# A change to a kernel

A Trainium2 kernel in raw Bass. Each change is traced through the code before it is run; then its result is given, and at the end why.

## The inputs

From the reference program:

~~~python
kernel_name = 'mk_gnn_preln_d4_gnn_r8_e9ac5d'
~~~

The reference program's inputs, by name, type and shape:

~~~text
x: float32 [12500, 64]
src: int32 [212500]
dst: int32 [212500]
edge_attr_16: float32 [212500, 16]
edge_weight: float32 [212500]
L0_gnn_W_l: float32 [64, 64]
L0_gnn_W_r: float32 [64, 64]
L0_gnn_att: float32 [64]
L0_gnn_bias: float32 [64]
L2_gnn_Wq: float32 [144, 64]
L2_gnn_bq: float32 [64]
L2_gnn_W0: float32 [144, 64]
L2_gnn_b0: float32 [64]
L2_gnn_g0: float32 [64]
L2_gnn_beta0: float32 [64]
L2_gnn_W1: float32 [64, 64]
L2_gnn_b1: float32 [64]
L2_gnn_g1: float32 [64]
L2_gnn_beta1: float32 [64]
L2_gnn_Wf: float32 [64, 1]
L2_gnn_bf: float32 [1]
L3_gnn_W_self: float32 [64, 64]
L3_gnn_b_self: float32 [64]
L3_gnn_W_neigh: float32 [64, 64]
L3_gnn_b_neigh: float32 [64]
~~~

## The kernel

This version passes the check below. Parts that the changes do not touch are left out, as marked.

~~~python
from contextlib import ExitStack
from collections import namedtuple
import numpy as np
import concourse.bass as bass
from concourse import mybir
P = 128
D = 64
F32 = mybir.dt.float32
BF16 = mybir.dt.bfloat16
I32 = mybir.dt.int32
U32 = mybir.dt.uint32
U8 = mybir.dt.uint8
# ... lines 13 to 15 left out
ds = bass.ds
EA = 16
G = 4
R = 8
CH = 3
SC = 3
RECD = 2 + EA
RECS = 3
NEG = -(2.0 ** 100)
EPS_NODE = 1e-5
EPS_MLP = 1e-6
DST, SRC = 0, 1
class Sizes:
    def __init__(self, n, e):
# ... lines 30 to 32 left out
        self.NBK = -(-(self.NB + 1) // G) * G
        self.PADKEY = self.NB * P
        self.C = -(-(e + P) // (P * CH * SC * 2)) * (CH * SC * 2)
        self.EP = self.C * P
        self.STEPS = -(-(e // P + self.NB) // (G * R)) * (G * R)
# ... lines 38 to 44 stand in the diff
    return namedtuple("Named", values.keys())(*values.values())
def after(eng, sem, value, alone=False):
    if not (isinstance(value, int) and value <= 0):
        eng.wait_ge(sem, value)
        if alone:
            eng.nop(nofuse=True)
class Links:
    def __init__(self, eng, sem, per):
        self.eng, self.sem, self.per = eng, sem, per
    def run(self, n):
        self.start, self.n = n * self.per, 0
    def __call__(self, ins):
        self.n += 1
        ins.then_inc(self.sem, 1)
        self.eng.wait_ge(self.sem, self.start + self.n)
    def end(self):
        assert self.n == self.per, self.n
# ... lines 62 to 64 left out
    return ap.unsqueeze(2).broadcast_to([P, ap.shape[1], d])
def rows_of(ap, m):
    return ap.unsqueeze(1).broadcast_to([P, m, ap.shape[1]])
class Group:
# ... lines 69 to 80 stand in the diff
        turn(t // R, t % R)
    with eng.Fori(lead, z.NIT) as it:
        for j in range(R):
            turn(it, j)
    for t in range(z.NG, z.NG + lag_max):
        turn(t // R, t % R)
def counted(eng, n, body):
# ... lines 88 to 100 stand in the diff
        (k.beta1[:], io.beta1.partition_broadcast(P)), (k.wf[:], io.Wf.partition_broadcast(P)),
        (k.wfb[:], io.bf.partition_broadcast(P)),
        (k.w3[:, 0, :], io.W_selfT), (k.w3[:, 1, :], io.W_neighT),
        (k.b3[:], io.b_self.partition_broadcast(P)), (k.b3n[:], io.b_neigh.partition_broadcast(P)),
    ]
    s = k.csem
    with nc.Block() as block:
        @block.sync
        def _(sp):
            for out, src in loads:
                sp.dma_start(out, src).then_inc(s.consts, 16)
# ... lines 112 to 119 stand in the diff
            pool.iota(k.iota[:], [[1, P]], base=0, channel_multiplier=0,
                      allow_small_or_imprecise_dtypes=True).then_inc(s.iota, 1)
            pool.iota(k.pidx[:], [[0, 1]], base=0, channel_multiplier=1,
                      allow_small_or_imprecise_dtypes=True).then_inc(s.iota, 1)
        @block.vector
        def _(v):
            link = Links(v, s.clink, 13)
            link.run(0)
            v.memset(k.wqe4[:], 0.0).then_inc(s.wqe_clear, 1)
            v.wait_ge(s.iota, 2)
# ... lines 130 to 139 left out
            v.tensor_scalar(k.w1g[:], k.w1[:], k.g0[:], None, ALU.mult).then_inc(s.weights_scaled, 1)
# ... lines 141 to 154 left out
        def _(pe):
# ... lines 156 to 158 left out
            pe.matmul(k.bank[2][0:D, 0:1], k.centre[:], k.wfcol[:], start=True, stop=True).then_inc(s.products, 1)
def norm_vector(v, k, z, link, s, n):
# ... lines 161 to 165 left out
    v.tensor_scalar(k.nstat[:, 2, :], k.nstat[:, 1, :], 1.0 / D, EPS_NODE, ALU.mult, ALU.add).then_inc(s.nvar_done, 1)
    v.wait_ge(s.nsqrt_done, n + 1)
    link(v.reciprocal(k.nstat[:, 1, :], k.nstat[:, 0, :]))
    link(v.scalar_tensor_tensor(k.hbuf, k.hbuf, 0.0, over_features(k.nstat[:, 1, :]), ALU.max, ALU.mult))
def norm_scalar(a, k, s, n):
    a.wait_ge(s.nvar_done, n + 1)
    a.activation(k.nstat[:, 0, :], k.nstat[:, 2, :], ACT.Sqrt).then_inc(s.nsqrt_done, 1)
def rank_edges(v, k, z, key, n):
    s, cc = k.s1, z.C // CH
    rank_link = s.rank_link[key]
    link = Links(v, rank_link, 13 + (2 if key == DST else 0) + 2 * z.SJ + z.NBUCK + CH * 3 * z.NBUCK)
# ... lines 177 to 180 left out
    first = link.start + link.n
    with v.Fori(0, z.NBUCK) as b:
        v.tensor_scalar(k.same[:], k.hi[:], k.iota[:, ds(b, 1)], None, ALU.is_equal, ALU.add,
                        accum_out=k.cnt[:, ds(b, 1)]).then_inc(rank_link, 1)
        v.wait_ge(rank_link, first + b + 1)
    link.n += z.NBUCK
    v.tensor_copy(k.cnt2[:], k.cnt[:]).then_inc(s.counted, 1)
# ... lines 188 to 203 left out
    last = z.NB - 1
# ... lines 205 to 211 left out
    v.scalar_tensor_tensor(k.off2[:], k.step_no[:], float(P), k.off[:], ALU.mult, ALU.add).then_inc(s.off_sum, 1)
# ... lines 213 to 217 left out
    v.tensor_scalar(k.blk128[:], k.blk[:], float(P), None, ALU.mult).then_inc(s.tables_done, 1)
    for part in range(CH):
        cols = slice(part * cc, (part + 1) * cc)
        at = link.start + link.n
        with v.Fori(0, z.NBUCK) as b:
            v.tensor_scalar(k.same[:, 0:cc], k.hi[:, cols], k.iota[:, ds(b, 1)], None, ALU.is_equal).then_inc(rank_link, 1)
# ... lines 224 to 228 left out
            v.copy_predicated(o.pos_int[:, cols], k.same[:, 0:cc], k.run[:]).then_inc(rank_link, 1)
# ... lines 230 to 233 left out
def sort_and_project(nc, io, z, k):
    s, NG25 = k.s1, z.NBK // G
    units = z.C // SC
    with nc.Block() as block:
        @block.sync
        def _(sp):
            sp.dma_start(k.x[:], io.x.rearrange("(b p) d -> p b d", p=P)).then_inc(s.x_loaded, 16)
            sp.dma_start(k.order[DST].key_int[:], io.dst.rearrange("(p c) -> p c", p=P)).then_inc(s.dst_loaded, 16)
            sp.dma_start(k.order[SRC].key_int[:], io.src.rearrange("(p c) -> p c", p=P)).then_inc(s.src_loaded, 16)
            sp.dma_start(k.w, io.w.rearrange("(p c) -> p c", p=P)).then_inc(s.w_loaded, 16)
            def tables_to_dram(n, key):
# ... lines 245 to 248 left out
                sp.dma_start(k.offs[key], k.off_dram[key].partition_broadcast(1)).then_inc(s.tables_in, 16)
                sp.dma_start(k.blks[key][:, 1:P * z.SJ + 1], k.blk_dram[key].partition_broadcast(1)).then_inc(s.tables_in, 16)
# ... lines 251 to 254 left out
            def load_attr(it, half):
                u = 2 * it + half
                after(sp, s.staged, u - 1)
                sp.dma_start(k.attr_in[:, half], attr[:, ds(u * SC, SC), :]).then_inc(s.attr_loaded[half], 16)
# ... lines 259 to 267 left out
        def _(a):
            norm_scalar(a, k, s, 0)
            a.wait_ge(s.norm_done, 1)
            def project(i):
                a.activation(k.hs[:], k.hbuf[:, ds(i * G, G), :], ACT.Copy).then_inc(s.hs_done, 1)
                a.wait_ge(s.hsT_done, i + 1)
                a.activation(k.hTn[:], k.bank[6][0:D, :], ACT.Copy).then_inc(s.hT_done, 1)
# ... lines 275 to 277 left out
                a.activation(k.tab[:, ds(i * G, G), 0:D], pr[:, :, D:2 * D], ACT.Copy).then_inc(s.xl_done, 1)
            with a.Fori(0, NG25) as i:
                project(i)
            def stage(key, n, it, half):
# ... lines 282 to 286 left out
                if key == DST:
                    a.wait_ge(s.attr_loaded[half], 16 * (it + 1))
# ... lines 289 to 293 left out
                a.activation(k.pos_st[:, half], o.pos_int[:, cols], ACT.Copy).then_inc(s.staged, 1)
# ... lines 295 to 308 left out
        def _(pe):
            def project(i):
# ... lines 311 to 314 left out
                pe.wait_ge(s.hT_done, i + 1)
# ... lines 316 to 321 left out
            def count_sums(n):
                pe.wait_ge(s.counted, n + 1)
                pe.matmul(k.bank[0][:, 0:z.NBUCK], k.before[:], k.cnt2[:], start=True, stop=True)
                pe.matmul(k.bank[1][:, 0:z.NBUCK], k.ones[:], k.cnt2[:], start=True, stop=True).then_inc(s.count_sums, 1)
# ... lines 326 to 329 left out
        def _(v):
# ... lines 331 to 334 left out
            v.tensor_copy(k.pidx2[:], k.pidx[:]).then_inc(s.norm_done, 1)
# ... lines 336 to 348 left out
        def _(pool):
            pool.iota(k.step_no[:], [[1, z.SJ]], base=0, channel_multiplier=z.SJ,
                      allow_small_or_imprecise_dtypes=True).then_inc(s.step_no_done, 1)
            def scatter(key, it, half, n):
                u = 2 * it + half
                dram, width = (k.recd_dram, RECD) if key == DST else (k.recs_dram, RECS)
                after(pool, s.staged, n * units + u + 1, alone=True)
                for c in range(SC):
                    pool.indirect_dma_start(
                        dram, bass.IndirectOffsetOnAxis(ap=k.pos_st[:, half, c:c + 1].bitcast(U32), axis=0),
                        k.rec[:, half, c, 0:width], None).then_inc(s.scattered[half], 16)
            for n, key in ((0, DST), (1, SRC)):
                with pool.Fori(0, units // 2) as it:
                    for half in range(2):
                        scatter(key, it, half, n)
            for half in range(2):
# ... lines 365 to 382 stand in the diff
        @block.sync
        def _(sp):
            sp.dma_start(k.b128[:], k.b128_dram[DST].partition_broadcast(P)).then_inc(s.table_in, 16)
            def load_windows(g):
                after(sp, s.s_done, g.c - R + 1)
                for i in range(G):
                    off = sp.value_load(k.offs[DST][0:1, ds(g.n * G + i, 1)], min_val=0, max_val=z.E)
                    sp.dma_start(k.win[:, g.at, i, :], k.recd_dram[ds(off, P), :]).then_inc(s.win_loaded[g.at], 16)
            pipelined(sp, z, layer, [(0, load_windows)])
        @block.gpsimd
        def _(pool):
            def gather(g):
                after(pool, s.s_done, g.c - R + 1, alone=True)
# ... lines 396 to 402 stand in the diff
        @block.scalar
# ... lines 404 to 455 stand in the diff
                after(pe, s.hotT_done, g.c, alone=True)
# ... lines 457 to 508 stand in the diff
            start(v.tensor_scalar(k.fresh[:, 1:z.STEPS], k.fresh[:, 1:z.STEPS], NEG, None, ALU.mult))
            start(v.memset(k.fresh[:, 0:1], NEG))
            start(v.memset(k.peak[:, 0:1], NEG))
            def one_hots(g):
# ... lines 513 to 521 left out
            def logits(g):
                after(v, s.relu_done, g.c + 1)
                v.scalar_tensor_tensor(k.tmp[:], z_p(g.two), 0.2, k.tmp[:], ALU.mult, ALU.add).then_inc(s.lr_done, 1)
                after(v, s.lr_done, g.c + 1)
                t = k.tmp[:].rearrange("p (g d) -> p g d", g=G)
# ... lines 527 to 537 stand in the diff
                link(v.tensor_tensor_scan(now, fresh, k.ms[:, g.two], k.peak[:, ds(g.n * G, 1)], ALU.add, ALU.max))
                link(v.tensor_tensor(k.dp[:], before, fresh, ALU.add))
                v.tensor_tensor(k.dd[:, g.two, 0], k.dp[:], now, ALU.subtract)
# ... lines 541 to 546 stand in the diff
                after(v, s.s_done, g.c + 1)
                v.tensor_tensor(k.ts[:], sum_p, over_features(k.cc[:, g.two, 1], D + 1), ALU.mult).then_inc(s.ts_done, 1)
                b = [v.value_load(k.blks[DST][0:1, ds(g.n * G + i, 1)], min_val=0, max_val=z.NB - 1) for i in range(G + 1)]
                nodes = [k.acc[:, ds(x, 1), :].rearrange("p a d -> p (a d)") for x in b]
                after(v, s.ts_done, g.c + 1)
                for i in range(G):
# ... lines 553 to 574 stand in the diff
            sp.dma_start(k.b128[:], k.b128_dram[SRC].partition_broadcast(P)).then_inc(s.table_in, 16)
            def load_windows(g):
                after(sp, s.w_sum, g.c - R + 1)
                for i in range(G):
                    off = sp.value_load(k.offs[SRC][0:1, ds(g.n * G + i, 1)], min_val=0, max_val=z.E)
                    sp.dma_start(k.win[:, g.at, i, 0:RECS], k.recs_dram[ds(off, P), :]).then_inc(s.win_loaded[g.at], 16)
            pipelined(sp, z, layer, [(0, load_windows)])
        @block.gpsimd
        def _(pool):
            def gather(g):
                after(pool, s.w_sum, g.c - R + 1, alone=True)
                after(pool, s.win_loaded[g.at], loaded(g), alone=True)
                for i in range(G):
# ... lines 588 to 590 left out
                    ).then_inc(s.gathered[g.at], 16)
            pipelined(pool, z, layer, [(0, gather)])
        @block.tensor
        def _(pe):
            def sums(g):
                after(pe, s.w_hot, g.c + 1, alone=True)
# ... lines 597 to 603 stand in the diff
        @block.vector
        def _(v):
            v.wait_ge(s.table_in, 16 * (layer + 1))
            def weigh(g):
                after(v, s.win_loaded[g.at], loaded(g))
                v.tensor_tensor(k.lo[:, g.two], k.win[:, g.at, :, 1], k.b128[:, ds(g.n * G, G)],
                                ALU.subtract).then_inc(s.w_lo, 1)
# ... lines 611 to 617 stand in the diff
                after(v, s.w_sum, g.c + 1)
                for i in range(G):
                    b = v.value_load(k.blks[SRC][0:1, ds(g.n * G + i + 1, 1)], min_val=0, max_val=z.NB - 1)
                    node = k.acc[:, ds(b, 1), 0:D].rearrange("p a d -> p (a d)")
                    v.tensor_tensor(node, node, sum_p(g)[:, i, :], ALU.add).then_inc(s.w_acc1, 1)
# ... lines 623 to 630 stand in the diff
    after(pe, s.h0_done, m + 1, alone=True)
    after(pe, s.hT_done[0], m, alone=True)
# ... lines 633 to 679 stand in the diff
        last = v.scalar_tensor_tensor(k.t1[:, g, :], k.bank[5][:, g * P:g * P + D], k.rstd[:, 0, g:g + 1], k.w1b[:],
                                      ALU.mult, ALU.add)
    last.then_inc(s.t_done, 1)
def mlp_h1(a, k, m):
    s = k.s
    after(a, s.t_done, m + 1)
    after(a, s.hT_p_done[1], m)
    a.activation(k.h1[:], k.t1[:], ACT.Relu).then_inc(s.h1_done, 1)
def mlp_turn1(pe, k, m):
    s = k.s
    after(pe, s.h1_done, m + 1, alone=True)
    after(pe, s.hT_done[1], m, alone=True)
# ... lines 692 to 706 stand in the diff
    last.then_inc(s.second_done, 1)
def second_p(k):
    return k.bank[7][:, 0:G * (D + 1)].rearrange("p (g d) -> p g d", g=G)
# ... lines 710 to 720 stand in the diff
    v.tensor_scalar(out, k.dot[:], k.wfb[:], 0.0, ALU.add, ALU.max).then_inc(s.logit_done, 1)
def close_layer(nc, z, k, layer, table):
    s, n = k.s, layer
    with nc.Block() as block:
        @block.vector
        def _(v):
            link = Links(v, s.close_link[layer], {0: 10, 1: 1, 2: 10}[layer] + 6)
            link.run(0)
            if layer != 1:
                v.memset(k.top[:], NEG).then_inc(s.top_set, 1)
                v.wait_ge(s.top_set, layer // 2 + 1)
                with v.Fori(0, z.NB) as b:
                    at = v.value_load(k.lasts[0:1, ds(b, 1)], min_val=0, max_val=z.STEPS)
                    v.tensor_scalar(k.top[:, ds(b, 1)], k.peak[:, ds(at, 1)], 0.0, None, ALU.add).then_inc(s.top_done, 1)
                v.wait_ge(s.top_done, z.NB * (layer // 2 + 1))
# ... lines 736 to 738 left out
                v.wait_ge(s.self_exp, layer // 2 + 1)
                c0, c1 = k.nstat[:, 0, :], k.nstat[:, 1, :]
                tmp, sums = k.tab[:, :, 0:D], k.acc[:, :, 0:D]
                link(v.tensor_tensor(k.acc[:], k.acc[:], over_features(c0, D + 1), ALU.mult))
                link(v.tensor_tensor(k.acc[:, :, D], k.acc[:, :, D], c1, ALU.add))
                v.wait_ge(s.own_in, 16 * (layer // 2 + 1))
# ... lines 745 to 757 left out
            v.memset(k.acc[:], 0.0).then_inc(s.norm_done, 1)
        @block.scalar
        def _(a):
            if layer != 1:
                a.wait_ge(s.self_diff, layer // 2 + 1)
                a.activation(k.nstat[:, 0:2, :], k.nstat[:, 0:2, :], ACT.Exp).then_inc(s.self_exp, 1)
            norm_scalar(a, k, s, n)
        @block.sync
        def _(sp):
            if layer != 1:
                own = k.xl_dram if layer == 0 else k.q_dram
                sp.dma_start(k.hbuf, own.rearrange("(b p) d -> p b d", p=P)).then_inc(s.own_in, 16)
            if table is not None:
                sp.wait_ge(s.norm_done, n + 1)
                sp.dma_start(table.rearrange("(b p) d -> p b d", p=P), k.hbuf).then_inc(s.h_out, 16)
                sp.wait_ge(s.h_out, 16 if layer == 0 else 32)
def mlp_nodes(nc, z, k):
# ... lines 775 to 781 stand in the diff
        @block.scalar
        def _(a):
            def group(i):
                a.activation(k.hs[:], k.hbuf[:, ds(i * G, G), :], ACT.Copy).then_inc(s.hs_done, 1)
                a.wait_ge(s.hsT_done, i + 1)
                a.activation(k.hTn[:], bank[3][0:D, :], ACT.Copy).then_inc(s.hTn_done, 1)
                a.wait_ge(s.ab_done, i + 1)
                after(a, s.a_out, 16 * i)
# ... lines 790 to 811 stand in the diff
        @block.tensor
        def _(pe):
            def group(i):
                after(pe, s.hs_done, i + 1, alone=True)
# ... lines 816 to 824 left out
                mlp_turn0(pe, k, 0, i)
                mlp_first(pe, k, i)
                mlp_turn1(pe, k, i)
                mlp_second(pe, k, i)
# ... lines 829 to 834 stand in the diff
                v.tensor_tensor(b_st, grouped(1), rows_of(k.bq0[:], G), ALU.add).then_inc(s.b_done, 1)
# ... lines 836 to 844 stand in the diff
    s, groups = k.s, z.NBK // G
    full = z.N // P
    with nc.Block() as block:
        @block.scalar
        def _(a):
            a.wait_ge(s.own_in, 48)
            def group(i):
                for part, src in ((0, k.hbuf), (1, k.acc)):
                    n = 2 * i + part
                    a.activation(k.hs[:], src[:, ds(i * G, G), 0:D], ACT.Copy).then_inc(s.l_hs, 1)
                    a.wait_ge(s.l_hsT, n + 1)
                    a.activation(k.hTn[:], k.bank[6][0:D, :], ACT.Copy).then_inc(s.l_hT, 1)
# ... lines 857 to 859 left out
        def _(pe):
            def group(i):
# ... lines 862 to 875 left out
        def _(v):
            link = Links(v, s.l_link, 2)
            def group(i):
# ... lines 879 to 887 left out
        def _(sp):
            sp.dma_start(k.hbuf, k.h3_dram.rearrange("(b p) d -> p b d", p=P)).then_inc(s.own_in, 16)
            sp.wait_ge(s.l_x, groups)
            sp.dma_start(io.out[0:full * P, :].rearrange("(b p) d -> p b d", p=P), k.x[:, 0:full, :]).then_inc(s.out_done, 16)
            rest = z.N - full * P
            if rest:
                sp.dma_start(io.out[full * P:z.N, :], k.x[0:rest, full, :]).then_inc(s.out_done, 16)
            sp.wait_ge(s.out_done, 32 if rest else 16)
def build(nc, io, n, e):
    z = Sizes(n, e)
# ... lines 898 to 903 stand in the diff
            return out
        def sem(name):
            return top.enter_context(nc.semaphore(name))
        def sb(name, shape, dt=F32, ctx=top):
            return ctx.enter_context(nc.sbuf_tensor(name, shape, dt))
# ... lines 909 to 919 left out
        k.b128_dram = [dram(f"b128{o}_dram", (P * z.SJ,), BF16) for o in "ds"]
        k.x = sb("x", [P, NBK, D])
        k.tab = sb("tab", [P, NBK, 2 * D])
        k.acc = sb("acc", [P, NBK, D + 1])
# ... lines 924 to 933 stand in the diff
        k.peak = sb("peak", [P, z.STEPS + 1])
        k.lasts = sb("lasts", [1, NBUCK], I32)
        k.steps = sb("steps", [4, P * z.SJ + 1], I32)
        k.offs = [k.steps[2 * o:2 * o + 1, 0:P * z.SJ] for o in (DST, SRC)]
        k.blks = [k.steps[2 * o + 1:2 * o + 2, :] for o in (DST, SRC)]
        k.ident = sb("ident", [P, P])
        k.identb = sb("identb", [P, P], BF16)
        k.iota = sb("iota", [P, P])
# ... lines 942 to 946 left out
        k.wqa = sb("wqa", [D, 2 * D])
        k.wqb = sb("wqb", [D, 2 * D])
        k.wqe4 = sb("wqe4", [G * RECD, G, 2 * D])
        k.iotab = sb("iotab", [P, P], BF16)
        k.bq0 = sb("bq0", [P, 2 * D])
# ... lines 952 to 959 left out
        k.bank = [top.enter_context(nc.psum_tensor(f"bank{i}", [P, 512], F32)) for i in range(8)]
        with ExitStack() as early:
# ... lines 962 to 972 left out
            k.before = sb("before", [P, P], ctx=early)
            k.ones = sb("ones", [P, P], ctx=early)
            k.csem = named(**{m: sem(m) for m in ("consts", "iota", "clink", "weights_scaled", "products", "wqe_clear", "wqe_in")})
# ... lines 976 to 978 left out
                pos_int=sb(f"pos_int{o}", [P, C], I32, early)) for o in "ds"]
# ... lines 980 to 982 left out
            k.run = sb("run", [P, C // CH], I32, early)
# ... lines 984 to 995 left out
            k.s1 = named(
                rank_link=[sem("rank_link_dst"), sem("rank_link_src")],
                ranked=[sem("ranked_dst"), sem("ranked_src")], tables_out=[sem("tables_out_dst"), sem("tables_out_src")],
                attr_loaded=[sem("attr_loaded0"), sem("attr_loaded1")], scattered=[sem("scattered0"), sem("scattered1")],
                **{m: sem("first_" + m) for m in (
                    "counted", "count_sums", "off_sum", "tables_done", "tables_in", "x_loaded", "dst_loaded",
                    "src_loaded", "w_loaded", "xl_done", "xl_out", "staged", "norm_done", "hs_done", "hsT_done", "hT_done",
# ... lines 1003 to 1011 stand in the diff
        k.tmp = sb("tmp", [P, G * D])
        k.ms = sb("ms", [P, 2, G])
        k.nme = sb("nme", [P, 2, G])
        k.dp = sb("dp", [P, G])
# ... lines 1016 to 1018 left out
        k.atT = sb("atT", [G * RECD, P])
        k.h0 = sb("h0", [P, 2, G, D])
        k.hT = sb("hT", [D, 2, G * P])
        k.sq = sb("sq", [P, 2, G, D])
# ... lines 1023 to 1041 stand in the diff
        close_layer(nc, z, k, 0, k.h1_dram)
        sum_edges(nc, z, k, 1, k.h1_dram)
        close_layer(nc, z, k, 1, None)
        mlp_nodes(nc, z, k)
# ... lines 1046 to 1049 left out
def kernel(**inputs):
# ... lines 1051 to 1074 left out
    for name, value in laid.items():
        value = _np.ascontiguousarray(value)
# ... lines 1077 to 1079 left out
    tensors["out"] = nc.dram_tensor("out", (n, D), F32, kind="ExternalOutput").ap()
    io = named(**tensors)
# ... lines 1082 to 1084 left out
~~~

## The check

Each version is built for the chip and then run in the instruction-level simulator with its race detector on. The run must end, and the outputs must be finite and agree with the reference within bounds. A version can fail by a data race, a semaphore race, a deadlock, NaN or inf, wrong values, a read of memory that it has not written, or a refusal by the build. The simulator fills memory that was never written with NaN and refuses most reads of bytes that still belong to an earlier tile.

## Change 1, to the kernel above

~~~diff
--- before.py
+++ after.py
@@ -38,7 +38,7 @@
         self.NG = self.STEPS // G
         self.NIT = self.NG // R
         self.SJ = -(-self.STEPS // P)
-        assert self.NIT >= 3 and self.STEPS >= self.C
+        assert self.NIT >= 4 and self.STEPS >= self.C
 class Place:
     pass
 def named(**values):
@@ -69,12 +69,12 @@
     def __init__(self, n, c, at, use):
         self.n, self.c, self.at, self.two, self.use = n, c, at, at % 2, use
 def pipelined(eng, z, layer, stages):
-    lag_max = max(lag for lag, _ in stages)
-    lead = max(-(-lag_max // R), 1)
+    lag_max = max(lag for lag, *_ in stages)
+    lead = 1 + -(-lag_max // R)
     def turn(it, j):
-        for lag, what in stages:
+        for lag, what, *more in stages:
             n = R * it + (j - lag)
-            if isinstance(n, int) and not 0 <= n < z.NG:
+            if isinstance(n, int) and not 0 <= n < z.NG + sum(more):
                 continue
             what(Group(n, (layer // 2) * z.NG + n, (j - lag) % R, layer * z.NIT + it + (j - lag) // R + 1))
     for t in range(lead * R):
@@ -88,13 +88,18 @@
     body(0)
     with eng.Fori(1, n) as i:
         body(i)
+def twice_counted(eng, n, body):
+    body(0)
+    body(1)
+    with eng.Fori(2, n) as i:
+        body(i)
 def load_constants(nc, io, z, k):
     loads = [
         (k.attw[:], io.att.partition_broadcast(P)), (k.bias0[:], io.bias.partition_broadcast(P)),
         (k.wlr[:, 0:D], io.W_l), (k.wlr[:, D:2 * D], io.W_r),
-        (k.wqa[:, 0:D], io.Wq[0:D, :]), (k.wqa[:, D:2 * D], io.W0[0:D, :]),
-        (k.wqb[:, 0:D], io.Wq[D:2 * D, :]), (k.wqb[:, D:2 * D], io.W0[D:2 * D, :]),
-        (k.bq0[:, 0:D], io.bq.partition_broadcast(P)), (k.bq0[:, D:2 * D], io.b0.partition_broadcast(P)),
+        (k.wqa[:, 0:D], io.W0[0:D, :]), (k.wqa[:, D:2 * D], io.Wq[0:D, :]),
+        (k.wqb[:, 0:D], io.W0[D:2 * D, :]), (k.wqb[:, D:2 * D], io.Wq[D:2 * D, :]),
+        (k.bq0[:, 0:D], io.b0.partition_broadcast(P)), (k.bq0[:, D:2 * D], io.bq.partition_broadcast(P)),
         (k.w1[:], io.W1), (k.g0[:], io.g0), (k.beta0[:], io.beta0),
         (k.w1b[:], io.b1.partition_broadcast(P)), (k.g1[:], io.g1.rearrange("(p a) -> p a", a=1)),
         (k.wfcol[:], io.Wf.rearrange("(p a) -> p a", a=1)),
@@ -112,8 +117,8 @@
             sp.wait_ge(s.wqe_clear, 1)
             for g in range(G):
                 at = slice(g * RECD + 2, (g + 1) * RECD)
-                sp.dma_start(k.wqe4[at, g, 0:D], io.Wq[2 * D:2 * D + EA, :]).then_inc(s.wqe_in, 16)
-                sp.dma_start(k.wqe4[at, g, D:2 * D], io.W0[2 * D:2 * D + EA, :]).then_inc(s.wqe_in, 16)
+                sp.dma_start(k.wqe4[at, g, D:2 * D], io.Wq[2 * D:2 * D + EA, :]).then_inc(s.wqe_in, 16)
+                sp.dma_start(k.wqe4[at, g, 0:D], io.W0[2 * D:2 * D + EA, :]).then_inc(s.wqe_in, 16)
             sp.wait_ge(s.wqe_in, 32 * G)
         @block.gpsimd
         def _(pool):
@@ -365,18 +370,17 @@
                 pool.wait_ge(s.scattered[half], 16 * SC * units)
 def softmax_edges(nc, z, k, layer):
     s, bank, mlp = k.s, k.bank, layer == 2
-    first = z.NBK // G
+    first = k.first
     e_done, e0 = (s.logit_done, first) if mlp else (s.e_done, 0)
     table, width = (k.a2_dram, 2 * D) if mlp else (k.xl_dram, D)
-    late = 4 if mlp else 2
-    value = k.val if mlp else k.rows
+    columns = slice(2 * D - width, 2 * D)
     negT_p = bank[1].bitcast(BF16)[:, 0:G * P].rearrange("p (g n) -> p g n", g=G)
     atT_p = bank[1][0:G * RECD, 3 * P:4 * P]
     mx_p = bank[2].rearrange("p (g n) -> p g n", g=G)
     sum_p = bank[3][:, 0:G * (D + 1)].rearrange("p (g d) -> p g d", g=G)
-    me_p = bank[3][:, 2 * P + 64:2 * P + 64 + G]
+    me_p = (bank[3] if mlp else bank[4])[:, 3 * P:3 * P + G]
     def z_p(two):
-        return bank[0][:, 0:G * width] if mlp else bank[0][:, two * G * D:(two + 1) * G * D]
+        return bank[0 if mlp else 5 + two][:, 0:G * width]
     def loaded(g):
         return 16 * G * g.use
     with nc.Block() as block:
@@ -396,7 +400,7 @@
                 after(pool, s.win_loaded[g.at], loaded(g), alone=True)
                 for i in range(G):
                     pool.indirect_dma_start(
-                        k.rows[:, g.at, i, 0:width], None, table,
+                        k.rows[:, g.at, i, columns], None, table,
                         bass.IndirectOffsetOnAxis(ap=k.win[:, g.at, i, 0:1].bitcast(U32), axis=0)
                     ).then_inc(s.gathered[g.at], 16)
             pipelined(pool, z, layer, [(0, gather)])
@@ -404,52 +408,51 @@
         def _(a):
             def mask_logits(g):
                 after(a, e_done, e0 + g.n + 1)
-                after(a, s.ehT_done, g.c - 1)
-                for i in range(G):
-                    last = a.activation(k.eh[:, g.two, i, :], k.neg[:, g.at, i, :], ACT.Identity,
+                after(a, s.ehT_done, g.c - 3)
+                for i in range(G):
+                    last = a.activation(k.eh[:, g.at % 4, i, :], k.neg[:, g.at, i, :], ACT.Identity,
                                         bias=k.e[:, g.at, i:i + 1])
                 last.then_inc(s.eh_done, 1)
             def copy_one_hots(g):
                 after(a, s.negT_done, g.c + 1)
+                after(a, s.me_done, g.c - R + 1)
                 if mlp:
+                    after(a, s.z_done, g.c)
                     a.activation(k.atT[:], atT_p, ACT.Copy)
-                a.activation(k.hotT[:, g.at % 4], negT_p, ACT.Copy, scale=-1.0 / NEG, bias=1.0).then_inc(s.hotT_done, 1)
+                a.activation(k.hotT[:, g.at], negT_p, ACT.Copy, scale=-1.0 / NEG, bias=1.0).then_inc(s.hotT_done, 1)
             def relu(g):
                 after(a, s.z_done, g.c + 1)
                 after(a, s.e_done, g.c)
                 a.activation(k.tmp[:], z_p(g.two), ACT.Relu, scale=0.8).then_inc(s.relu_done, 1)
-            def take_z(g):
-                after(a, s.z_done, g.c + 1)
-                q = z_p(0).rearrange("p (g d) -> p g d", g=G)
-                a.activation(k.val[:, g.at, :, 0:D], q[:, :, 0:D], ACT.Copy)
-                mlp_h0(a, k, q[:, :, D:2 * D], g.two, first + g.n)
             def exp_peaks(g):
                 after(a, s.dd_done, g.c + 1)
+                after(a, s.sum_link, G * (g.c - 1))
                 a.activation(k.cc[:, g.two], k.dd[:, g.two], ACT.Exp).then_inc(s.cc_done, 1)
             def exp_logits(g):
                 after(a, s.nme_done, g.c + 1)
                 after(a, s.s_done, g.c - 1)
                 after(a, s.eh_done, g.c + 1)
                 for i in range(G):
-                    last = a.activation(k.ph[:, g.two, i, :], k.eh[:, g.two, i, :], ACT.Exp,
+                    last = a.activation(k.ph[:, g.two, i, :], k.eh[:, g.at % 4, i, :], ACT.Exp,
                                         bias=k.nme[:, g.two, i:i + 1])
                 last.then_inc(s.ph_done, 1)
             if mlp:
                 pipelined(a, z, layer, [
-                    (2, lambda g: mlp_rstd_guess(a, k, 0, first + g.n)), (late, mask_logits), (3, lambda g: mlp_square1(a, k, first + g.n)),
-                    (1, copy_one_hots), (2, lambda g: mlp_h1(a, k, first + g.n)), (1, take_z), (2, lambda g: mlp_copy1(a, k, first + g.n)),
-                    (1, lambda g: mlp_copy0(a, k, first + g.n)), (3, lambda g: mlp_rstd_guess(a, k, 1, first + g.n)),
-                    (late, exp_peaks), (late, exp_logits), (1, lambda g: mlp_square0(a, k, first + g.n))])
+                    (3, lambda g: mlp_copy(a, k, 1, first + g.n)), (2, lambda g: mlp_copy(a, k, 0, first + g.n)),
+                    (1, copy_one_hots), (3, lambda g: mlp_square1(a, k, first + g.n)),
+                    (2, lambda g: mlp_square0(a, k, first + g.n)), (4, exp_logits), (3, mask_logits), (4, exp_peaks),
+                    (2, lambda g: mlp_h1(a, k, first + g.n)),
+                    (1, lambda g: mlp_h0(a, k, k.rows[:, g.at, :, 0:D], g.two, first + g.n, z_kept=True))])
             else:
-                pipelined(a, z, layer, [(late, mask_logits), (1, copy_one_hots), (1, relu), (late, exp_peaks), (late, exp_logits)])
+                pipelined(a, z, layer, [(0, copy_one_hots), (1, relu), (2, mask_logits), (4, exp_peaks), (4, exp_logits)])
         @block.tensor
         def _(pe):
             def sums(g):
-                pe.wait_ge(s.ones_set, layer // 2 + 1)
+                pe.wait_ge(s.ones_set, 1)
                 after(pe, s.ph_done, g.c + 1, alone=True)
                 after(pe, s.ts_done, g.c, alone=True)
                 for i in range(G):
-                    last = pe.matmul(sum_p[:, i, :], k.ph[:, g.two, i, :], value[:, g.at, i, 0:D + 1], start=True, stop=True)
+                    last = pe.matmul(sum_p[:, i, :], k.ph[:, g.two, i, :], k.rows[:, g.at, i, D:2 * D + 1], start=True, stop=True)
                 last.then_inc(s.s_done, 1)
             def turn_one_hots(g):
                 after(pe, s.neg_done, g.c + 1, alone=True)
@@ -457,52 +460,54 @@
                 for i in range(G):
                     last = pe.transpose(negT_p[:, i, :], k.neg[:, g.at, i, :], k.identb[:])
                 if mlp:
-                    after(pe, s.z_done, g.c, alone=True)
                     last = pe.transpose(atT_p, k.win[:, g.at].rearrange("p g c -> p (g c)"), k.ident[:])
                 last.then_inc(s.negT_done, 1)
             def turn_logits(g):
                 after(pe, s.eh_done, g.c + 1, alone=True)
                 after(pe, s.ms_done, g.c, alone=True)
                 for i in range(G):
-                    last = pe.transpose(mx_p[:, i, :], k.eh[:, g.two, i, :], k.ident[:])
+                    last = pe.transpose(mx_p[:, i, :], k.eh[:, g.at % 4, i, :], k.ident[:])
                 last.then_inc(s.ehT_done, 1)
             def add_rows(g):
-                after(pe, s.gathered[g.at], loaded(g), alone=True)
+                zp = z_p(g.two).rearrange("p (g d) -> p g d", g=G)
                 if mlp:
-                    after(pe, s.h0_done, first + g.n, alone=True)
+                    after(pe, s.z_kept, g.c - z.NG, alone=True)
                 else:
                     after(pe, s.e_done, g.c - 1, alone=True)
-                zp = z_p(g.two).rearrange("p (g d) -> p g d", g=G)
-                rows = k.rows[:, g.at, :, 0:width] if mlp else k.rows[:, g.at, :, 0:D]
-                pe.matmul(zp, k.ident[:], rows, start=True, stop=False, skip_group_check=True)
+                    after(pe, s.gathered[g.at], loaded(g), alone=True)
+                    pe.matmul(zp, k.ident[:], k.rows[:, g.at, :, columns], start=True, stop=False, skip_group_check=True)
                 after(pe, s.hotT_done, g.c + 1, alone=True)
                 if mlp:
-                    pe.matmul(z_p(0), k.atT[:], k.wqe4[:], start=False, stop=False, skip_group_check=True)
+                    pe.matmul(z_p(0), k.atT[:], k.wqe4[:], start=True, stop=False, skip_group_check=True)
                 for i in range(G):
                     b = pe.value_load(k.blks[DST][0:1, ds(g.n * G + i + 1, 1)], min_val=0, max_val=z.NB - 1)
-                    last = pe.matmul(zp[:, i, :], k.hotT[:, g.at % 4, i, :],
+                    last = pe.matmul(zp[:, i, :], k.hotT[:, g.at, i, :],
                                      k.tab[:, ds(b, 1), 0:width].rearrange("p a d -> p (a d)"),
                                      start=False, stop=(i == G - 1), skip_group_check=True)
                 last.then_inc(s.z_done, 1)
             def peaks_of_edges(g):
                 after(pe, s.ms_done, g.c + 1, alone=True)
-                for i in range(G):
-                    last = pe.matmul(me_p[:, i:i + 1], k.hotT[:, g.at % 4, i, :], k.ms[:, g.two, i:i + 1],
+                after(pe, s.nme_done, g.c, alone=True)
+                if mlp:
+                    after(pe, s.ts_done, g.c, alone=True)
+                for i in range(G):
+                    last = pe.matmul(me_p[:, i:i + 1], k.hotT[:, g.at, i, :], k.ms[:, g.two, i:i + 1],
                                      start=True, stop=True)
                 last.then_inc(s.me_done, 1)
             if mlp:
                 pipelined(pe, z, layer, [
-                    (late + 1, sums), (1, turn_one_hots), (late, turn_logits), (1, add_rows),
-                    (2, lambda g: mlp_turn1(pe, k, first + g.n)), (late, peaks_of_edges), (1, lambda g: mlp_turn0(pe, k, g.two, first + g.n)),
-                    (2, lambda g: mlp_second(pe, k, first + g.n)), (1, lambda g: mlp_first(pe, k, first + g.n))])
+                    (0, turn_one_hots), (2, lambda g: mlp_turn1(pe, k, first + g.n)),
+                    (1, lambda g: mlp_turn0(pe, k, g.two, first + g.n)), (3, turn_logits),
+                    (2, lambda g: mlp_second(pe, k, first + g.n)), (1, lambda g: mlp_first(pe, k, first + g.n)),
+                    (3, peaks_of_edges), (0, add_rows), (3, sums)])
             else:
-                pipelined(pe, z, layer, [(late + 1, sums), (1, turn_one_hots), (late, turn_logits), (1, add_rows),
-                                  (late, peaks_of_edges)])
+                pipelined(pe, z, layer, [(0, turn_one_hots), (4, peaks_of_edges), (5, sums), (0, add_rows), (2, turn_logits)])
         @block.vector
         def _(v):
             start = Links(v, s.start_link, 4)
             start.run(layer // 2)
-            v.memset(value[:, :, :, D:D + 1], 1.0).then_inc(s.ones_set, 1)
+            if layer == 0:
+                v.memset(k.rows[:, :, :, 2 * D:2 * D + 1], 1.0).then_inc(s.ones_set, 1)
             link = Links(v, s.peak_link, 2)
             v.wait_ge(s.table_in, 16 * (layer + 1))
             start(v.tensor_tensor(k.fresh[:, 1:z.STEPS], k.b128[:, 1:z.STEPS], k.b128[:, 0:z.STEPS - 1], ALU.not_equal))
@@ -527,11 +532,12 @@
                 v.tensor_tensor(t, t, rows_of(k.attw[:], G), ALU.mult).then_inc(s.att_done, 1)
                 after(v, s.att_done, g.c + 1)
                 v.tensor_reduce(k.e[:, g.at], t, AX, ALU.add).then_inc(s.e_done, 1)
-            def step_peaks(g):
+            def peaks(g):
+                link.run(g.c)
                 after(v, s.ehT_done, g.c + 1)
+                after(v, s.me_done, g.c - 1)
                 v.tensor_reduce(k.ms[:, g.two], mx_p, AX, ALU.max).then_inc(s.ms_done, 1)
-            def running_peaks(g):
-                link.run(g.c)
+                after(v, s.cc_done, g.c - 1)
                 after(v, s.ms_done, g.c + 1)
                 before, now = k.peak[:, ds(g.n * G, G)], k.peak[:, ds(g.n * G + 1, G)]
                 fresh = k.fresh[:, ds(g.n * G, G)]
@@ -541,6 +547,7 @@
                 v.tensor_tensor(k.dd[:, g.two, 1], k.ms[:, g.two], now, ALU.subtract).then_inc(s.dd_done, 1)
             def minus_peaks_of_edges(g):
                 after(v, s.me_done, g.c + 1)
+                after(v, s.ph_done, g.c - 1)
                 v.tensor_scalar(k.nme[:, g.two], me_p, -1.0, None, ALU.mult).then_inc(s.nme_done, 1)
             def add_sums(g):
                 after(v, s.cc_done, g.c + 1)
@@ -553,22 +560,29 @@
                     v.scalar_tensor_tensor(nodes[i + 1], nodes[i], k.cc[:, g.two, 0, i:i + 1], k.ts[:, i, :],
                                            ALU.mult, ALU.add).then_inc(s.sum_link, 1)
                     v.wait_ge(s.sum_link, g.c * G + i + 1)
+            def add_gathered(g):
+                after(v, s.gathered[g.at], loaded(g))
+                after(v, s.z_done, g.c + 1)
+                v.tensor_tensor(k.rows[:, g.at, :, 0:2 * D], bank[0].rearrange("p (g d) -> p g d", g=G),
+                                k.rows[:, g.at, :, 0:2 * D], ALU.add).then_inc(s.z_kept, 1)
+            def rstds(g):
+                past = isinstance(g.n, int) and g.n == z.NG
+                mlp_rstd(v, k, 2 * first + g.n, (first + g.n + (0 if past else 1), first + g.n))
             if mlp:
                 pipelined(v, z, layer, [
-                    (0, one_hots), (2, lambda g: mlp_t(v, k, first + g.n)), (late, step_peaks), (late, running_peaks),
-                    (late, minus_peaks_of_edges), (3, lambda g: mlp_var(v, k, 1, first + g.n)), (late + 1, add_sums),
-                    (3, lambda g: mlp_logit(v, k, k.e[:, g.at], first + g.n)), (1, lambda g: mlp_var(v, k, 0, first + g.n))])
+                    (0, one_hots), (3, lambda g: mlp_sums(v, k, 1, first + g.n)), (2, lambda g: mlp_sums(v, k, 0, first + g.n)),
+                    (2, rstds, 1), (4, minus_peaks_of_edges),
+                    (2, lambda g: mlp_t(v, k, first + g.n)), (3, lambda g: mlp_logit(v, k, k.e[:, g.at], first + g.n)),
+                    (1, add_gathered), (4, add_sums), (3, peaks)])
             else:
-                pipelined(v, z, layer, [
-                    (0, one_hots), (late, step_peaks), (late, running_peaks), (late, minus_peaks_of_edges),
-                    (1, logits), (late + 1, add_sums)])
+                pipelined(v, z, layer, [(3, logits), (0, one_hots), (4, peaks), (5, minus_peaks_of_edges), (6, add_sums)])
 def sum_edges(nc, z, k, layer, table):
     s = k.s
     def loaded(g):
         return 16 * G * g.use
     def sum_p(g):
         return k.bank[g.two][:, 0:G * D].rearrange("p (g d) -> p g d", g=G)
-    weighted = (k.eh, k.ph)
+    weighted = k.ph
     with nc.Block() as block:
         @block.sync
         def _(sp):
@@ -597,7 +611,7 @@
                 after(pe, s.w_acc, g.c - 1, alone=True)
                 after(pe, s.gathered[g.at], loaded(g), alone=True)
                 for i in range(G):
-                    last = pe.matmul(sum_p(g)[:, i, :], weighted[0][:, g.two, i, :], k.rows[:, g.at, i, 0:D],
+                    last = pe.matmul(sum_p(g)[:, i, :], weighted[:, g.two, i, :], k.rows[:, g.at, i, 0:D],
                                      start=True, stop=True)
                 last.then_inc(s.w_sum, 1)
             pipelined(pe, z, layer, [(1, sums)])
@@ -611,7 +625,7 @@
                 after(v, s.w_lo, g.c + 1)
                 after(v, s.w_sum, g.c - 1)
                 for i in range(G):
-                    last = v.tensor_scalar(weighted[0][:, g.two, i, :], k.iota[:], k.lo[:, g.two, i:i + 1],
+                    last = v.tensor_scalar(weighted[:, g.two, i, :], k.iota[:], k.lo[:, g.two, i:i + 1],
                                            k.win[:, g.at, i, 2:3], ALU.is_equal, ALU.mult)
                 last.then_inc(s.w_hot, 1)
             def add_sums(g):
@@ -623,8 +637,11 @@
                     v.wait_ge(s.w_acc1, g.c * G + i + 1)
                 v.memset(k.pidx2[:], 0.0).then_inc(s.w_acc, 1)
             pipelined(v, z, layer, [(0, weigh), (2, add_sums)])
-def mlp_h0(a, k, z, two, m):
-    s = k.s
+def mlp_h0(a, k, z, two, m, z_kept=False):
+    s = k.s
+    if z_kept:
+        after(a, s.z_kept, m - k.first + 1)
+    after(a, s.hT_p_done[0], m - 1)
     a.activation(k.h0[:, two], z, ACT.Relu).then_inc(s.h0_done, 1)
 def mlp_turn0(pe, k, two, m):
     s = k.s
@@ -633,47 +650,45 @@
     for g in range(G):
         last = pe.transpose(k.bank[4][0:D, g * P:(g + 1) * P], k.h0[:, two, g, :], k.ident[:])
     last.then_inc(s.hT_p_done[0], 1)
-def mlp_copy0(a, k, m):
-    s = k.s
-    after(a, s.hT_p_done[0], m + 1)
-    a.activation(k.hT[:, 0], k.bank[4][0:D, :], ACT.Copy).then_inc(s.hT_done[0], 1)
+def mlp_copy(a, k, norm, m):
+    s = k.s
+    after(a, s.hT_p_done[norm], m + 1)
+    after(a, (s.first_done, s.second_done)[norm], m)
+    a.activation(k.hT[:, norm], k.bank[(4, 6)[norm]][0:D, :], ACT.Copy).then_inc(s.hT_done[norm], 1)
 def mlp_first(pe, k, m):
     s = k.s
     after(pe, s.hT_done[0], m + 1, alone=True)
     after(pe, s.t_done, m, alone=True)
+    after(pe, s.sq_done[0], m, alone=True)
     for g in range(G):
         last = pe.matmul(k.bank[5][:, g * P:(g + 1) * P], k.hT[:, 0, g * P:(g + 1) * P], k.w1c[:], start=True, stop=True)
     last.then_inc(s.first_done, 1)
 def mlp_square0(a, k, m):
     s = k.s
     after(a, s.first_done, m + 1)
-    after(a, s.var_done[0], m)
+    after(a, s.ss_done[0], m)
     hc = k.bank[5].rearrange("p (g d) -> p g d", g=G)[:, :, D:2 * D]
     a.activation(k.sq[:, 0], hc, ACT.Square).then_inc(s.sq_done[0], 1)
-def mlp_var(v, k, norm, m):
+def mlp_sums(v, k, norm, m):
     s = k.s
     after(v, s.sq_done[norm], m + 1)
     v.tensor_reduce(k.ss[:, norm], k.sq[:, norm], AX, ALU.add).then_inc(s.ss_done[norm], 1)
-    after(v, s.ss_done[norm], m + 1)
-    v.tensor_scalar(k.var[:, norm], k.ss[:, norm], 1.0 / D, EPS_MLP, ALU.mult, ALU.add).then_inc(s.var_done[norm], 1)
-def mlp_rstd_guess(a, k, norm, m):
-    s = k.s
-    after(a, s.var_done[norm], m + 1)
-    a.activation(k.lnv[:, norm], k.var[:, norm], ACT.Ln).then_inc(s.ln_done[norm], 1)
-    after(a, s.ln_done[norm], m + 1)
-    a.activation(k.guess[:, norm], k.lnv[:, norm], ACT.Exp, scale=-0.5).then_inc(s.guess_done[norm], 1)
-def newton(v, k, norm, m):
-    s = k.s
-    link = Links(v, s.newton_link[norm], 3)
-    link.run(m)
-    after(v, s.guess_done[norm], m + 1)
-    r, out = k.guess[:, norm], k.rstd[:, norm]
-    link(v.tensor_tensor(out, r, r, ALU.mult))
-    link(v.scalar_tensor_tensor(out, out, -0.5, k.var[:, norm], ALU.mult, ALU.mult))
-    link(v.scalar_tensor_tensor(out, out, 1.5, r, ALU.add, ALU.mult))
+def mlp_rstd(v, k, n, sums):
+    for norm in range(2):
+        after(v, k.s.ss_done[norm], sums[norm])
+    link = Links(v, k.s.newton_link, 12)
+    link.run(n)
+    r, rr, var = k.rstd[:], k.yy[:], k.var[:]
+    link(v.tensor_scalar(var, k.ss[:], 1.0 / D, EPS_MLP, ALU.mult, ALU.add))
+    link(v.tensor_scalar(rr.bitcast(I32), var.bitcast(I32), 1, None, ALU.logical_shift_right))
+    link(v.tensor_scalar(r.bitcast(I32), rr.bitcast(I32), -1.0, float(0x5F3759DF), ALU.mult, ALU.add))
+    for _ in range(3):
+        link(v.tensor_tensor(rr, r, r, ALU.mult))
+        link(v.scalar_tensor_tensor(rr, rr, -0.5, var, ALU.mult, ALU.mult))
+        link(v.scalar_tensor_tensor(r, rr, 1.5, r, ALU.add, ALU.mult))
+    link.end()
 def mlp_t(v, k, m):
     s = k.s
-    newton(v, k, 0, m)
     after(v, s.first_done, m + 1)
     after(v, s.h1_done, m)
     for g in range(G):
@@ -692,15 +707,11 @@
     for g in range(G):
         last = pe.transpose(k.bank[6][0:D, g * P:(g + 1) * P], k.h1[:, g, :], k.ident[:])
     last.then_inc(s.hT_p_done[1], 1)
-def mlp_copy1(a, k, m):
-    s = k.s
-    after(a, s.hT_p_done[1], m + 1)
-    after(a, s.second_done, m)
-    a.activation(k.hT[:, 1], k.bank[6][0:D, :], ACT.Copy).then_inc(s.hT_done[1], 1)
 def mlp_second(pe, k, m):
     s = k.s
     after(pe, s.hT_done[1], m + 1, alone=True)
     after(pe, s.logit_done, m, alone=True)
+    after(pe, s.sq_done[1], m, alone=True)
     for g in range(G):
         last = pe.matmul(k.bank[7][:, g * (D + 1):(g + 1) * (D + 1)], k.hT[:, 1, g * P:(g + 1) * P], k.w2c[:],
                          start=True, stop=True)
@@ -710,11 +721,10 @@
 def mlp_square1(a, k, m):
     s = k.s
     after(a, s.second_done, m + 1)
-    after(a, s.var_done[1], m)
+    after(a, s.ss_done[1], m)
     a.activation(k.sq[:, 1], second_p(k)[:, :, 0:D], ACT.Square).then_inc(s.sq_done[1], 1)
 def mlp_logit(v, k, out, m):
     s = k.s
-    newton(v, k, 1, m)
     after(v, s.second_done, m + 1)
     v.tensor_tensor(k.dot[:], second_p(k)[:, :, D], k.rstd[:, 1], ALU.mult).then_inc(s.dot_done, 1)
     after(v, s.dot_done, m + 1)
@@ -775,7 +785,7 @@
     s, groups, bank = k.s, z.NBK // G, k.bank
     dst = k.a2_dram.rearrange("(b p) d -> p b d", p=P)
     own = k.q_dram.rearrange("(b p) d -> p b d", p=P)
-    a_st, b_st, zs = k.rows[:, 0], k.rows[:, 1], k.rows[:, 2]
+    a_st, b_st, zs = [k.rows[:, r, :, 0:2 * D] for r in range(3)]
     def grouped(b):
         return bank[b].rearrange("p (g d) -> p g d", g=G)
     with nc.Block() as block:
@@ -790,22 +800,20 @@
                 a.activation(a_st, grouped(0), ACT.Copy).then_inc(s.a_done, 1)
                 after(a, s.zs_done, i + 1, alone=True)
                 a.activation(k.tab[:, ds(i * G, G), :], b_st, ACT.Copy).then_inc(s.b_kept, 1)
-                mlp_h0(a, k, zs[:, :, D:2 * D], 0, i)
-                mlp_copy0(a, k, i)
+                mlp_h0(a, k, zs[:, :, 0:D], 0, i)
+                mlp_copy(a, k, 0, i)
                 mlp_square0(a, k, i)
-                mlp_rstd_guess(a, k, 0, i)
                 mlp_h1(a, k, i)
-                mlp_copy1(a, k, i)
+                mlp_copy(a, k, 1, i)
                 mlp_square1(a, k, i)
-                mlp_rstd_guess(a, k, 1, i)
-            counted(a, groups, group)
+            twice_counted(a, groups, group)
         @block.sync
         def _(sp):
             def group(i):
                 sp.wait_ge(s.a_done, i + 1)
                 sp.dma_start(dst[:, ds(i * G, G), :], a_st).then_inc(s.a_out, 16)
                 sp.wait_ge(s.zs_done, i + 1)
-                sp.dma_start(own[:, ds(i * G, G), :], zs[:, :, 0:D]).then_inc(s.q_out, 16)
+                sp.dma_start(own[:, ds(i * G, G), :], zs[:, :, D:2 * D]).then_inc(s.q_out, 16)
             counted(sp, groups, group)
             sp.wait_ge(s.q_out, 16 * groups)
             sp.wait_ge(s.a_out, 16 * groups)
@@ -829,6 +837,8 @@
             counted(pe, groups, group)
         @block.vector
         def _(v):
+            v.memset(k.ss[:], 1.0).then_inc(s.ss_set, 1)
+            v.wait_ge(s.ss_set, 1)
             def group(i):
                 v.wait_ge(s.a_done, i + 1)
                 after(v, s.b_kept, i)
@@ -836,9 +846,11 @@
                 v.wait_ge(s.b_done, i + 1)
                 after(v, s.q_out, 16 * i)
                 v.tensor_tensor(zs, b_st, a_st, ALU.add).then_inc(s.zs_done, 1)
-                mlp_var(v, k, 0, i)
-                mlp_t(v, k, i)
-                mlp_var(v, k, 1, i)
+                for norm in range(2):
+                    mlp_sums(v, k, norm, i)
+                    mlp_rstd(v, k, 2 * i + norm, (i + 1, i + norm))
+                    if norm == 0:
+                        mlp_t(v, k, i)
                 mlp_logit(v, k, k.eself[:, ds(i * G, G)], i)
             counted(v, groups, group)
 def last_nodes(nc, io, z, k):
@@ -898,6 +910,7 @@
     NBK, NBUCK, C = z.NBK, z.NBUCK, z.C
     with ExitStack() as top:
         k = Place()
+        k.first = NBK // G
         names = []
         def sems(**more):
             out = named()
@@ -924,10 +937,10 @@
         k.top = sb("top", [P, NBK])
         k.eself = sb("eself", [P, NBK])
         half = R * G * P // 2
-        shared = sb("shared", [P, max(NBK * D, 2 * half)])
+        shared = sb("shared", [P, max(NBK * D, 3 * half)])
         k.hbuf = shared[:, 0:NBK * D].rearrange("p (b d) -> p b d", d=D)
         k.neg = shared[:, 0:half].bitcast(BF16).rearrange("p (r g n) -> p r g n", r=R, g=G)
-        k.hotT = shared[:, half:2 * half].rearrange("p (r g n) -> p r g n", r=4, g=G)
+        k.hotT = shared[:, half:3 * half].rearrange("p (r g n) -> p r g n", r=R, g=G)
         k.nstat = sb("nstat", [P, 3, NBK])
         k.b128 = sb("b128", [P, P * z.SJ], BF16)
         k.fresh = sb("fresh", [P, z.STEPS], BF16)
@@ -1003,9 +1016,8 @@
                     "proj_done", "nlink", "nvar_done", "nsqrt_done", "step_no_done")})
             sort_and_project(nc, io, z, k)
         k.win = sb("win", [P, R, G, RECD])
-        k.rows = sb("rows", [P, R, G, 2 * D])
-        k.val = sb("val", [P, R, G, D + 1])
-        k.eh = sb("eh", [P, 2, G, P])
+        k.rows = sb("rows", [P, R, G, 2 * D + 1])
+        k.eh = sb("eh", [P, 4, G, P])
         k.ph = sb("ph", [P, 2, G, P])
         k.e = sb("e", [P, R, G])
         k.lo = sb("lo", [P, 2, G])
@@ -1023,19 +1035,19 @@
         k.t1 = sb("t1", [P, G, D])
         k.h1 = sb("h1", [P, G, D])
         k.dot = sb("dot", [P, G])
-        k.ss, k.var, k.lnv, k.guess, k.rstd = [sb(t, [P, 2, G]) for t in ("ss", "var", "lnv", "guess", "rstd")]
+        k.ss, k.var, k.yy, k.rstd = [sb(t, [P, 2, G]) for t in ("ss", "var", "yy", "rstd")]
         k.s = named(
             win_loaded=[sem(f"win_loaded{r}") for r in range(R)], gathered=[sem(f"gathered{r}") for r in range(R)],
             close_link=[sem(f"close_link{i}") for i in range(3)],
             **{m: [sem(m + "0"), sem(m + "1")] for m in (
-                "hT_done", "hT_p_done", "sq_done", "ss_done", "var_done", "ln_done", "guess_done", "newton_link")},
+                "hT_done", "hT_p_done", "sq_done", "ss_done")},
             **{m: sem(m) for m in (
                 "table_in", "s_done", "eh_done", "ehT_done", "negT_done", "hotT_done", "z_done", "e_done", "relu_done",
                 "dd_done", "cc_done", "nme_done", "ph_done", "ts_done", "neg_done", "me_done", "ms_done", "ones_set",
                 "start_link", "peak_link", "lo_done", "lr_done", "att_done", "sum_link",
                 "w_sum", "w_hot", "w_acc", "w_acc1", "w_lo",
-                "h0_done", "first_done", "t_done", "h1_done", "second_done", "dot_done", "logit_done",
-                "own_in", "q_out", "top_set", "top_done", "self_diff", "self_exp", "nvar_done", "nsqrt_done", "norm_done", "h_out",
+                "newton_link", "z_kept", "h0_done", "first_done", "t_done", "h1_done", "second_done", "dot_done", "logit_done",
+                "own_in", "q_out", "ss_set", "top_set", "top_done", "self_diff", "self_exp", "nvar_done", "nsqrt_done", "norm_done", "h_out",
                 "hs_done", "hsT_done", "hTn_done", "ab_done", "a_out", "a_done", "b_done", "zs_done", "b_kept",
                 "l_hs", "l_hsT", "l_hT", "l_y", "l_x", "l_link", "out_done")})
         softmax_edges(nc, z, k, 0)
~~~

### Trace

1. The diff, in order.
- `Sizes`: assertion becomes `NIT >= 4`.
- `pipelined`: `lead` is one larger; a stage may carry one extra trip.
- `twice_counted` is new.
- Constants: W0 takes columns 0:64 and Wq takes 64:128 in `wqa`, `wqb`, `bq0` and `wqe4`.
- `softmax_edges`: gathers land in `columns`; layer 0 uses banks 5/6 for z and bank 4 for `me_p`; layer 2 uses bank 3 columns 384:388 for `me_p`. `eh` has 4 slots, `hotT` 8. `add_gathered`/`z_kept`, `rstds`, and new lags and stage orders.
- `sum_edges`: weights go in `ph`.
- MLP helpers: `mlp_copy`, `mlp_sums`, and `mlp_rstd` with `newton_link` x12; Ln/Exp guesses are gone.
- `mlp_nodes`: swapped halves, `ss` memset.
- Allocation: `shared` 3*half, `rows` 129 wide, `val` gone, `eh` 4 slots, `yy` new, semaphores changed.

2. Pipeline arithmetic. The largest lag is 6 (layer 0 vector), so `lead = 2`: turns 0..15 are Python, `Fori(2, NIT)` covers 16..NG-1, and the tail has `lag_max` turns. In layer 2 vector, `lag_max` is 4, so the tail is NG..NG+3. `(2, rstds, 1)` admits n = NG at t = NG+2; n = NG+1 at t = NG+3 is rejected. All tail numbers are integers, so `g.n == z.NG` is decidable. The larger assertion is an input property.

3. Does `rstds` wait for values that come? At turn t the vector engine runs sums1(t-3), sums0(t-2), rstds(t-2). With n = t-2 it waits `ss_done[0] >= first+n+1` and `ss_done[1] >= first+n`, both just produced. At n = NG it waits `first+NG` twice: sums0(NG-1) ran at t = NG+1 and sums1(NG-1) at t = NG+2. Links start at 12*(2*first+n); `mlp_nodes` consumed indices 0..2*first-1. The count is 3 + 3*3 = 12, matching `Links(..., 12)`.

4. First read of `ss[:, 1]`: in `mlp_nodes`, norm 0 of i = 0 runs before any sums for norm 1. `v.memset(k.ss[:], 1.0)` with `ss_set` supplies it. `mlp_t(n)` takes `rstd[:, 0]` right after rstds(n). `mlp_logit(t-3)` takes `rstd[:, 1]`, whose sums came from group n-1 = t-3. Both are the right groups.

5. Is the integer estimate sound? The shift is a raw-bit operation; the Trainium skill (DVE raw-bit mode) says logical shifts are exact. The second step goes through fp32: about 5e8 becomes about 1.1e9, inside int32, rounded to some tens of units, far below the mantissa error of the estimate. Three Newton steps bring 3% to about 1e-3, 5e-6, then fp32 rounding. `rr = rr*-0.5*var`, `r = (rr+1.5)*r` is the right formula, and each step is linked. `var` is at least 1e-6. No NaN appears.

6. Layer 0 addresses. `columns = slice(64, 128)`; z takes those, and sums take `D:2*D+1` = 64..128 with ones at column 128. Later writers (`sum_edges` gather, whose matmul reads 0:D, `mlp_nodes` staging 0:128, layer 2 gather and `add_gathered` 0:128) do not name column 128 in printed lines. `ones_set >= 1` therefore holds once for both layers. The body of the layer 1 gather is left out.

7. Layer 0 order, turn t. PE: onehots(t), me(t-4), sums(t-5), rows(t), eT(t-2). ACT: hotT(t), relu(t-1), mask(t-2), exp_peaks(t-4), exp_logits(t-4). DVE: logits(t-3), one_hots(t), peaks(t-4), minus(t-5), add_sums(t-6).
ACT mask(t-2) needs DVE logits(t-2), turn t+1. DVE turn t needs eT(t-4) from PE turn t-2, me(t-5) from PE turn t-1, and s(t-6) from PE turn t-1, whose `ph` came in ACT turn t-2. These precede ACT turn t. ACT exp_logits(t-4) needs minus(t-4) at DVE turn t+1, hence me(t-4) at PE turn t, second item, which needs ms(t-4) from DVE turn t. DVE peaks(t-3) ahead of it needs eT(t-3), PE turn t-1, fed by ACT turn t-1. PE turn t-1's eT waits ms(t-4), DVE turn t, available. No cycle is found.

8. Layer 0 banks. z alternates 5 and 6; `e_done >= g.c-1` frees the bank two groups back, and logits waits for relu, so ACT and DVE do not read it together. `me_p` in bank 4 is rewritten after `nme_done >= g.c`. Bank 3 is rewritten after `ts_done >= g.c`.

9. Layer 2 order, turn t. PE: onehots(t), turn1(t-2), turn0(t-1), eT(t-3), second(t-2), first(t-1), me(t-3), rows(t), sums(t-3). PE second and first need ACT copies at turn t+1, items 1 and 2, fed by PE turn1/turn0 earlier in turn t. PE me(t-3) needs DVE peaks(t-3), last in DVE turn t; ahead of it add_sums(t-4) needs sums(t-4), last in PE turn t-1, which needs ph(t-4) from ACT turn t. That needs minus(t-4), DVE turn t, item 5, behind sums1(t-3) and sums0(t-2), which need ACT squares at turn t, ahead of exp_logits. Those need second(t-3) and first(t-2) in PE turn t-1. ACT mask(t-3) needs logit(t-3), ahead of DVE add_sums. ACT h0(t-1) needs add_gathered(t-1), fed by rows(t-1) in PE turn t-1, whose hotT comes as ACT turn t item 3. This closes without a cycle.

10. Layer 2 bank 3 holds both sums and peaks. Can PE write while DVE reads? me(g) waits for `nme_done` and `ts_done` of g-1; sums(g) waits for `ph_done` of g, behind `nme_done` of g. Closed. Bank 5: ACT square0 and DVE `mlp_t` both read it, but `mlp_t` follows rstds, which follows `sq_done[0]`. Bank 7 is the same through `sq_done[1]`. PE first/second add waits for the squares.

11. Bank 0 in layer 2: PE waits `z_kept >= g.c - NG` = n, so add_gathered(n-1) is complete. The atT matmul now has `start=True` over 512 columns and 128 partitions, and the hotT matmuls accumulate into it. The gathered rows are added on DVE with one PSUM and one SBUF input, legal. ACT waits `z_kept >= n+1` before h0; PE sums are behind that through eh and ph.

12. Buffer reuse. `hotT`: `me_done >= g.c-7` covers g-8. `atT`: `z_done >= g.c` replaces the removed PE wait. `eh`: `ehT_done >= g.c-3` covers the transpose of g-4, and the wait on `e_done` or `logit_done` of g covers exp_logits(g-4), because DVE reaches it after add_sums(g-4). `ms`, `dd`, `nme`, `cc`: `me_done`, `cc_done`, `ph_done`, `sum_link` each cover g-2. `h0` with two = 0 always in `mlp_nodes`: the wait is m-1 only, but `mlp_copy(0, i-1)` already waited for `hT_p_done[0] >= i` on ACT.

13. Halves: W0 first in `wqa`, `wqb`, `wqe4`, `bq0`; h0 reads 0:D; `q_out` stores D:2D; sums use D:2D. Consistent. The bodies of 141 to 154 and 816 to 824 are left out.

14. Space: `val` frees 8320 bytes, `rows` adds 128, `eh` adds 4096, `shared` adds at most 8192, and the small tiles shrink. Net growth is near 4 KiB at most; the total cannot be formed.

15. Nothing printed breaks. The riskiest new access is DVE's in-place `add_gathered` into `rows`, closed by `after(a, s.z_kept, m - k.first + 1)` and the `z_kept` wait on PE. Remaining doubt is the unseen `one_hots` body and the space total. The forecast is a pass.

Verdict before the run: it passes the check (chance of passing: 80 in 100).

### Result

The version passed the check.

## Why change 1 passed

A near version failed with a data race:

~~~text
PsumBankConflict: PSUM bank conflict (core 0): Activation READ(bank0) and the earlier PE WRITE(bank0) both use PSUM bank 0, partitions 0-31, and nothing orders them: the earlier instruction is PE instruction #221 and engine Activation is only synchronized with PE instructions through #220.
Prior Instruction I-2975 :  PE Matmult out=[dt.float32@bank0_set+256:[[512, 128], [1, 256]]] in=[dt.float32@rows_set+580:[[4128, 128], [129, 4], [1, 64]], dt.float32@ident_set:[[128, 128], [1, 128]]] start_tensor_calc=True stop_tensor_calc=False tile_size=(128, 128) tile_position=(0, 0) 
[cut]
~~~

From that version to this one (the hunks that bear on the fault; 4 others are left out):

~~~diff
--- before.py
+++ after.py
@@ -379,7 +379,7 @@
     mx_p = bank[2].rearrange("p (g n) -> p g n", g=G)
     sum_p = bank[3][:, 0:G * (D + 1)].rearrange("p (g d) -> p g d", g=G)
-    me_p = bank[3][:, 2 * P + 64:2 * P + 64 + G]
+    me_p = (bank[3] if mlp else bank[4])[:, 3 * P:3 * P + G]
     def z_p(two):
-        return bank[0][:, 0:G * width] if mlp else bank[0][:, two * G * D:(two + 1) * G * D]
+        return bank[0 if mlp else 5 + two][:, 0:G * width]
     def loaded(g):
         return 16 * G * g.use
~~~

The easiest place to break was the layer 0 z accumulator. `add_rows` waits for z's readers only through `after(pe, s.e_done, g.c - 1, alone=True)`, so PE may write group g's z while `relu` on Activation still reads group g-1's. This version gives the groups separate banks: `return bank[0 if mlp else 5 + two][:, 0:G * width]`. The same wait then covers the bank's previous user, g-2, whose `relu` and `logits` are finished.

The near version put both halves in `bank[0]`. Its message names a PE write at `bank0_set+256`, the half of `two` = 1, with input `rows_set+580` = 516 + 64, slot 1 from column 64. The Activation reader is not printed in full; likely it is `relu` of the group before. Distinct columns do not help: the Trainium skill's PSUM page states that two engines on one bank and quadrant collide even at disjoint columns, and the message applies the same rule.

The kernel before the change shared bank 0 safely because PE ran `(late, turn_logits)` ahead of `(1, add_rows)`. With `late` = 2 that transpose needed the previous group's `eh_done`, hence its `e_done` and its `relu`. The new order `(0, add_rows), (2, turn_logits)` drops that protection, and the separate banks replace it. The same hunk moves layer 0's `me_p` to bank 4, away from `sum_p` in bank 3.

On a chip. No chip run of this version is shown, and a pass in the simulator leaves that open.

The trace in hindsight. The forecast was right. Step 8 decided it: banks 5 and 6 alternate, and `e_done >= g.c-1` frees the one used two groups back. It did not say that the old stage order had protected the shared bank. Step 15 ranked `add_gathered` as riskiest, while the near run broke on layer 0's z bank. Step 1 is too broad in saying that `lead` is one larger: for a pipeline whose largest lag is 0, such as `load_windows` on the sync engine, both formulas give 1. The result settles for the simulator the doubts about space, `NIT >= 4` and the left-out `one_hots` body; steps 6 and 13 also leaned on left-out lines. The integer rsqrt estimate of step 5 gave values within the check's bounds.

To carry over. When a pipeline's stage lags or order on TensorE change, check each PSUM bank split by column between two groups: the wait must cover the other group's reader as well as the same columns' earlier one, or the groups need separate banks.
